# A change to a kernel

A Trainium2 kernel in raw Bass. Each change is traced through the code before it is run; then its result is given, and at the end why.

## The inputs

The reference program's inputs, by name, type and shape:

~~~text
L0_attn_x: float32 [2, 512, 256]
L0_attn_w_qkv: float32 [768, 256]
L0_attn_w_out: float32 [256, 256]
L0_ffn_Wg: float32 [16, 256]
L0_ffn_W1: float32 [16, 176, 256]
L0_ffn_W3: float32 [16, 176, 256]
L0_ffn_W2: float32 [16, 256, 176]
L0_ffn_Ws1: float32 [352, 256]
L0_ffn_Ws3: float32 [352, 256]
L0_ffn_Ws2: float32 [256, 352]
L0_c: float32 [2, 256]
L0_wmod: float32 [256, 1536]
L1_attn_Wq: float32 [256, 256]
L1_attn_bq: float32 [256]
L1_attn_Wk: float32 [16, 256]
L1_attn_bk: float32 [16]
L1_attn_Wv: float32 [16, 256]
L1_attn_bv: float32 [16]
L1_attn_Wo: float32 [256, 256]
L1_attn_bo: float32 [256]
L1_ffn_w12: float32 [8, 256, 256]
L1_ffn_w3: float32 [8, 256, 128]
L1_ffn_router_w: float32 [8, 256]
L1_ffn_expert_bias: float32 [8]
L1_ffn_sw1: float32 [1024, 256]
L1_ffn_sw2: float32 [1024, 256]
L1_ffn_sw3: float32 [256, 1024]
L1_c: float32 [2, 256]
L1_wmod: float32 [256, 1536]
~~~

## The kernel

This version passes the check below. Parts that the changes do not touch are left out, as marked.

~~~python
from contextlib import ExitStack
import numpy as np
import concourse.bass as bass
from concourse import mybir
F32 = mybir.dt.float32
F32R = mybir.dt.float32r
I32 = mybir.dt.int32
ACT = mybir.ActivationFunctionType
ALU = mybir.AluOpType
X = mybir.AxisListType.X
P = 128
B, S, D = 2, 512, 256
KC = D // P
NT = S // P
H, DH = 16, 16
# ... lines 16 to 19 left out
EPS = 1e-5
# ... lines 21 to 33 left out
EXPERTS = [16, 8]
INTER = [176, 128]
SHARED = [352, 1024]
TILES = [-(-(EXPERTS[l] * INTER[l] + SHARED[l]) // P) for l in range(2)]
TW = 2 * D + D
# ... lines 39 to 44 stand in the diff
    ctx = ExitStack()
    with ctx:
        def sb(name, shape, dt=F32):
            return ctx.enter_context(nc.sbuf_tensor(name, shape, dt))
        def sem(name):
            return ctx.enter_context(nc.semaphore(name))
        PS = ctx.enter_context(nc.psum_tensor("PS", [P, 8, 512], F32))
# ... lines 52 to 56 left out
        ident = sb("ident", [P, P])
# ... lines 58 to 64 left out
        tri = sb("tri", [P, 16, 16])
        esel = sb("esel", [P, P + 1])
        ct = sb("ct", [P, 2, KC, B])
        sc = sb("sc", [P, 2, KC, B])
        wmod = [sb(f"wmod{l}", [P, KC, 6 * D]) for l in range(2)]
# ... lines 70 to 76 stand in the diff
        wqkv = [sb(f"wqkv_{n}", [P, KC, 3 * D], F32R) for n in ("hi", "lo")]
        wout = [[sb(f"wout{l}_{n}", [P, OC, D], F32R) for n in ("hi", "lo")] for l in range(2)]
        wq1 = [sb(f"wq1_{n}", [P, KC, D], F32R) for n in ("hi", "lo")]
        wkv1 = sb("wkv1", [P, KC, 2 * DH])
        wg = [sb(f"wg{l}", [P, KC, EXPERTS[l]]) for l in range(2)]
# ... lines 82 to 86 left out
        ebias = sb("ebias", [P, EXPERTS[1]])
        stats = sb("stats", [P, B, NT, 6])
        mv = sb("mv", [P, B, NT, 2])
# ... lines 90 to 95 stand in the diff
        qkR = [sb(f"qk_{n}", [P, 4, S], F32R) for n in ("hi", "lo")]
        qF = w_raw[:, :, :].rearrange("p k n -> p (k n)").rearrange("p (m t) -> p m t", t=S)
# ... lines 98 to 102 left out
        nmx = sb("nmx", [P, UNITS * NT])
# ... lines 104 to 124 stand in the diff
        fwR = [[wqkv[s][:, :, :].rearrange("p k n -> p (k n)")[:, a * TW:(a + 1) * TW] for a in range(2)] for s in range(2)]
        fsel = [sb(f"fsel{s}", [SELK, P], F32R) for s in range(2)]
        gact = [pr[b][:, 0:S] for b in range(B)]
        gu = [pr[b][:, S:2 * S] for b in range(B)]
        hid = [xn[:, 2 * b:2 * b + 2, :].rearrange("p t d -> p (t d)") for b in range(B)]
        hidR = [[qkR[a][:, b, :] for a in range(2)] for b in range(B)]
        in_names = ["ct", "wmod0", "wmod1", "x0", "x1", "wqkv", "ident", "mask", "tri", "esel", "wout0", "wq1",
                    "wkv1", "wout1", "wg0", "wg1", "bq", "bk", "bv", "bo", "ebias"]
        loaded = {n: sem(f"ld_{n}") for n in in_names}
        consts = sem("consts")
        split = sem("split")
        pool_order = sem("pool_order")
        dve_order = sem("dve_order")
        act_order = sem("act_order")
        sc_done = sem("sc_done")
        scb_done = sem("scb_done")
# ... lines 141 to 149 stand in the diff
        qhi = sem("qhi")
        qlo = sem("qlo")
        v_taken = sem("v_taken")
        v1_taken = sem("v1_taken")
        qF_ready = sem("qF_ready")
        scr0_written = [sem(f"scr0_written{m}") for m in range(4)]
        scr1_written = sem("scr1_written")
        q_cleared = sem("q_cleared")
        k1_loaded = sem("k1_loaded")
        o_first = sem("o_first")
        y_ps = sem("y_ps")
        x_new = sem("x_new")
        lg_ps = sem("lg_ps")
        z_ready = sem("z_ready")
        ez_ready = sem("ez_ready")
        cp_ready = sem("cp_ready")
        cT_ps = sem("cT_ps")
        cT_ready = sem("cT_ready")
        out_written = sem("out_written")
        at = []
        for l in range(2):
            at.append({n: sem(f"at{l}_{n}") for n in (
                "qk0", "qk1", "qk2", "qk3", "s", "mxd", "mt", "mhi", "mlo", "mw0", "mw1", "st", "p", "vs", "o", "oe", "den",
                "rd", "od", "oh", "ol")})
# ... lines 174 to 190 stand in the diff
            load("tri", tri[:, :, :], io["tri"])
            load("esel", esel[:, :], io["esel"])
# ... lines 193 to 298 left out
        def _(pool):
            order = [0]
            def then(ins):
                order[0] += 1
                ins.then_inc(pool_order, 1)
                pool.wait_ge(pool_order, order[0])
# ... lines 305 to 325 left out
            def ge(s, value):
                if not (isinstance(value, int) and value <= 0):
                    pool.wait_ge(s, value)
# ... lines 329 to 340 left out
            def attention(l):
# ... lines 342 to 351 left out
                for b, (start, end) in enumerate(((2, BQ + 2), (BQ + 2, QUADS))):
                    with pool.Fori(start, end) as g:
# ... lines 354 to 382 stand in the diff
                    for s in range(SLOTS):
                        if s:
                            pool.wait_ge(q_cleared, s)
                        nc.gpsimd.memset(qk[s][ROWS:ROWSM, 0:S].bitcast(F32), 0.0).then_inc(q_cleared, 1)
                    pool.wait_ge(q_cleared, SLOTS)
        @block.tensor
        def _(pe):
            def ge(s, value):
                if not (isinstance(value, int) and value <= 0):
                    pe.wait_ge(s, value)
            PASSES = ((0, 0), (0, 1), (1, 0))
            def product(dst, left, right, chunks, **flags):
                n, total = 0, chunks * len(PASSES)
                for c in range(chunks):
                    for a, b in PASSES:
# ... lines 398 to 405 stand in the diff
                    for k in range(KC):
# ... lines 407 to 414 stand in the diff
                        for k in range(KC):
# ... lines 416 to 424 stand in the diff
                            pe.wait_ge(modT_taken, 2)
# ... lines 426 to 432 stand in the diff
                pe.wait_ge(hl_ready, 2 * b + 2)
# ... lines 434 to 440 stand in the diff
                            lambda a, c: hR[a][:, c, b, :], KC).then_inc(proj, 1)
                for t in range(NT):
# ... lines 443 to 445 left out
                    if t % 2:
                        ins.then_inc(proj, 1)
# ... lines 448 to 502 left out
            def values(l, g, s, b):
                a = at[l]
                u = 4 * g + s
                h = s % 2
                if s == 0:
                    ge(a["oe"], g)
                if l == 0:
                    ge(a["vs"], u + 1)
                ge(a["p"], (l + 1) * (u + 1))
                for kb in range(NT):
                    if l == 0:
                        col, n = kb * KEYS0, min(KEYS0, S - kb * P)
                        v = Vs[s][:, kb, :]
                    else:
                        col, n = START1[kb], S - kb * P
                        v = V1[:, kb, b, :]
                    ins = nc.tensor.matmul(PS[s * VW:(s + 1) * VW, 6, kb * P:kb * P + n], v, pr[h][:, col:col + n],
                                           start=kb == 0, stop=kb == NT - 1, skip_group_check=True,
                                           tile_position=(0, s * VW))
                ins.then_inc(a["o"], 1)
            def denominators(l, g):
# ... lines 524 to 526 left out
                nc.tensor.matmul(PS[:, 7, :], esel[:, 0:P], oF[:, :], start=True, stop=True).then_inc(a["den"], 1)
            def attention(l):
# ... lines 529 to 531 left out
                def second(g, b):
                    for s in range(SLOTS):
                        if s < SLOTS - 1:
                            keys_major(l, g, s + 1, b)
                        elif isinstance(g, int) and g == BQ - 1:
# ... lines 537 to 545 stand in the diff
                first(BQ, 1)
# ... lines 547 to 558 left out
                second(QUADS - 1, 1)
# ... lines 560 to 565 stand in the diff
                pe.wait_ge(split, (2, 4)[l])
                for b in range(B):
                    pe.wait_ge(at[l]["ol"], BQ * (b + 1))
                    for t in range(NT):
                        ins = product(PS[:, 4 + 2 * b + t // 2, (t % 2) * D:(t % 2 + 1) * D],
                                      lambda a, c: oT[b][a][:, c, t * P:(t + 1) * P],
# ... lines 572 to 602 stand in the diff
                                                   hidR[b][a][:, t * P:(t + 1) * P], fwR[s][w][:, 2 * D:],
                                                   start=False, stop=True, skip_group_check=True)
                    ins.then_inc(f["w2"], 1)
                def up(p, s, b):
# ... lines 607 to 617 stand in the diff
                        up(p, s, 0)
                        if s == 1:
                            down(p, 0, 1)
                        elif not (isinstance(p, int) and p == 0):
                            down(p - 1, 1, 1)
# ... lines 623 to 629 stand in the diff
                    up(p, 0, 0)
# ... lines 631 to 634 left out
                else:
# ... lines 636 to 642 stand in the diff
            pe.wait_ge(loaded["wkv1"], 16)
            pe.wait_ge(split, 3)
            for b in range(B):
# ... lines 646 to 649 left out
                for m in range(KC):
                    product(PS[:, m, :], lambda a, c: wq1[a][:, c, m * P:(m + 1) * P],
                            lambda a, c: hR[a][:, c, b, :], KC).then_inc(proj, 1)
# ... lines 653 to 655 left out
                ins.then_inc(proj, 1)
# ... lines 657 to 660 left out
                ins.then_inc(proj, 1)
            pe.wait_ge(k1_loaded, 16 * 2 * B)
            pe.wait_ge(v1_taken, B)
# ... lines 664 to 670 stand in the diff
            def ge(s, value):
                if not (isinstance(value, int) and value <= 0):
# ... lines 673 to 689 stand in the diff
                    if b:
# ... lines 691 to 693 left out
                for i in range(2):
                    act.wait_ge(proj, 6 * b + 4 + i + 1)
                    act.wait_ge(consts, CONSTS)
                    for j in range(2):
                        ins = nc.scalar.activation(
# ... lines 699 to 704 stand in the diff
                nc.scalar.activation(mxT[0][:, b, :], PS[0:H * NT, 6, 0:P], ACT.Copy).then_inc(a["mhi"], 1)
# ... lines 706 to 744 left out
            attention(0)
# ... lines 746 to 779 stand in the diff
            act.wait_ge(act_order, 1)
            for b in range(B):
# ... lines 782 to 784 left out
                for m in range(KC):
                    act.wait_ge(proj, 6 * B + 4 * b + m + 1)
                    nc.scalar.activation(qF[:, m, :], PS[:, m, :], ACT.Identity, bias=bqs[:, m:m + 1], scale=SCALE)\
                        .then_inc(qF_ready, 1)
                act.wait_ge(proj, 6 * B + 4 * b + 3)
                nc.scalar.activation(qF[0:DH, 2, :], PS[0:DH, 2, :], ACT.Identity, bias=bk[:, :]).then_inc(qF_ready, 1)
                for m in range(3):
                    rows = P if m < 2 else DH
# ... lines 793 to 807 stand in the diff
            order = [0]
            def then(ins):
                order[0] += 1
                ins.then_inc(dve_order, 1)
                dve.wait_ge(dve_order, order[0])
            def ge(s, value):
                if not (isinstance(value, int) and value <= 0):
                    dve.wait_ge(s, value)
            tt, ts, stt = nc.vector.tensor_tensor, nc.vector.tensor_scalar, nc.vector.scalar_tensor_tensor
            dve.wait_ge(sc_done, 1)
            nc.vector.tensor_copy(scb[:, :, :], sc[:, :, :, :].rearrange("p l k b -> p (l k b)").unsqueeze(2)
# ... lines 819 to 826 stand in the diff
                    else:
# ... lines 828 to 873 stand in the diff
            then(stt(gabs, g, -1.0, g, ALU.mult, ALU.max))
            then(stt(g, gabs, 0.5, gsign, ALU.max, ALU.mult))
# ... lines 876 to 941 left out
            def add_attention(l):
                for b in range(B):
# ... lines 944 to 950 stand in the diff
                then(tt(Bv, other, own, ALU.is_equal))
                then(tt(Bv, Bv, tril[:, 0:m, 0:m].unsqueeze(1).to_broadcast(shape), ALU.mult))
                then(tt(A, A, Bv, ALU.add))
# ... lines 954 to 1025 stand in the diff
            norm(1)
            router0()
# ... lines 1028 to 1046 left out
def shape_tables():
# ... lines 1048 to 1055 left out
    tri = np.broadcast_to(np.tril(np.ones((16, 16)), -1), (P, 16, 16)).astype(np.float32)
    denominator = (q % VW == DH).astype(np.float32)
    esel = np.concatenate([denominator * (q // VW == np.arange(P)[None, :] // VW), denominator], 1).astype(np.float32)
    sel = []
# ... lines 1060 to 1067 stand in the diff
def chunked_T(w):
    return np.ascontiguousarray(w.T.reshape(KC, P, w.shape[0]))
# ... lines 1070 to 1072 left out
def ffn_tiles(w1, w3, w2, sel):
    tiles = sel.shape[0]
    pad = tiles * P - w1.shape[0]
    w1, w3, w2 = (np.pad(w, ((0, pad), (0, 0))).reshape(tiles, P, D) for w in (w1, w3, w2))
    up = [w.transpose(0, 2, 1).reshape(tiles, KC, P, P).transpose(0, 2, 1, 3).reshape(tiles, P, D) for w in (w1, w3)]
    return np.ascontiguousarray(np.concatenate(up + [w2, sel], 2))
def kernel(**inputs):
# ... lines 1080 to 1082 left out
    tables, sel = shape_tables()
    arrays = {
# ... lines 1085 to 1090 left out
        "wkv1": chunked_T(np.concatenate([i["L1_attn_Wk"], i["L1_attn_Wv"]], 0)),
        "wout1": by_output_rows(i["L1_attn_Wo"]),
# ... lines 1093 to 1104 stand in the diff
    nc = bacc.Bacc("TRN2", target_bir_lowering=False, num_devices=1)
    io = {k: nc.dram_tensor(f"in_{k}", v.shape, F32, kind="ExternalInput").ap() for k, v in arrays.items()}
# ... lines 1107 to 1110 left out
~~~

## The check

Each version is built for the chip and then run in the instruction-level simulator with its race detector on. The run must end, and the outputs must be finite and agree with the reference within bounds. A version can fail by a data race, a semaphore race, a deadlock, NaN or inf, wrong values, a read of memory that it has not written, or a refusal by the build. The simulator fills memory that was never written with NaN and refuses most reads of bytes that still belong to an earlier tile. The race detector takes semaphore waits and drains, with what follows from them, as order. Queue order serves between TensorE's matmuls and transposes, except in the row-tile case below; on another engine it does not order a compute instruction's write after an earlier compute instruction's read, whatever the distance. It also counts as data races, when nothing orders them, two engines on one PSUM bank and 32-partition quadrant, reads included; two matmuls from different row tiles of one tiling mode into one bank and quadrant; and two Pool instructions in which different Q7 cores both read or both write the same 16 partitions, the cores being counted from each operand's start partition. A wait on an engine's compute instruction covers its earlier compute instructions. Most reads of SBUF or PSUM bytes last written under another tensor's name are refused, padding included.

## Change 1, to the kernel above

~~~diff
--- before.py
+++ after.py
@@ -39,6 +39,8 @@
 SELK = 64
 SELW = TW + P
 ONES_ROW = 48
+EARLY = 2
+EU = 2 * EARLY
 CONSTS = 25
 RSQRT_MAGIC = float(0x5F3759DF)
 def build(nc, io, out):
@@ -70,7 +72,7 @@
         modT = sb("modT", [P, 2, 8, B])
         gate = sb("gate", [P, 2, 2, B, D])
         gsign, gabs = (wmod[l][:, :, :].rearrange("p k n -> p (k n)")[:, 0:2 * 2 * B * D] for l in range(2))
-        cmpA, cmpB = (wmod[l][:, :, :].rearrange("p k n -> p (k n)")[:, 0:NT * 16 * 16]
+        cmpA, cmpB = (wmod[l][:, :, :].rearrange("p k n -> p (k n)")[:, 0:B * NT * 16 * 16]
                       .rearrange("p (t a b) -> p t a b", a=16, b=16) for l in range(2))
         w_raw = sb("w_raw", [P, KC, 3 * D])
         w_flat = w_raw[:, :, :].rearrange("p k n -> p (k n)").rearrange("p (c n) -> p c n", n=D)
@@ -90,6 +92,7 @@
         ve = sb("ve", [P, B, NT])
         rs = sb("rs", [P, B, NT])
         nt_ = sb("nt", [P, B, NT])
+        nm = sb("nm", [P, B, NT])
         xn = sb("xn", [P, NT, D])
         hF = sb("hF", [P, KC, B, S])
         hR = [sb(f"h_{n}", [P, KC, B, S], F32R) for n in ("hi", "lo")]
@@ -104,21 +107,21 @@
         mxT = [sb(f"mxT_{n}", [H * NT, B, P], F32R) for n in ("hi", "lo")]
         pr = [sb(f"pr{s}", [P, SPAN1]) for s in range(2)]
         scb = pr[0][:, 0:2 * KC * B * P].rearrange("p (n q) -> p n q", q=P)
-        oF = sb("oF", [P, S])
-        oR = sb("oR", [P, S])
-        oN = sb("oN", [P, S])
+        o_parts = sb("o_parts", [P, 3, S])
+        oF, oR, oN = (o_parts[:, i, :] for i in range(3))
         oT = [[w[:, :, :, :].rearrange("p k b t -> p (k b t)").rearrange("p (c t) -> p c t", t=S) for w in hR],
               [w[:, :, :] for w in qkR]]
         mask_raw = pr[1][:, 0:3 * KEYS0 + 3 * P]
+        xnb = [xn[:, :, :], o_parts[:, 0:2, :].rearrange("p a t -> p (a t)").rearrange("p (t d) -> p t d", d=D)]
         ytmp = xn
-        lg = sb("lg", [P, NT, 16])
-        ez = sb("ez", [P, NT, 16])
-        prob = sb("prob", [P, NT, 16])
-        r4 = [sb(f"r4_{i}", [P, NT]) for i in range(2)]
-        gs = sb("gs", [P, NT, 4])
-        rank = sb("rank", [P, NT, 16])
-        masked = sb("masked", [P, NT, 16])
-        cR = sb("cR", [P, NT, 16], F32R)
+        lg = sb("lg", [P, B * NT, 16])
+        ez = sb("ez", [P, B * NT, 16])
+        prob = sb("prob", [P, B * NT, 16])
+        r4 = [sb(f"r4_{i}", [P, B * NT]) for i in range(2)]
+        gs = sb("gs", [P, B * NT, 4])
+        rank = sb("rank", [P, B * NT, 16])
+        masked = sb("masked", [P, B * NT, 16])
+        cR = sb("cR", [P, B * NT, 16], F32R)
         cparts = sb("cparts", [P, B, NT, SELK])
         cT = sb("cT", [SELK, B, S], F32R)
         fw = [sb(f"fw_raw{s}", [P, SELW]) for s in range(2)]
@@ -141,9 +144,10 @@
         mod_ps = sem("mod_ps")
         modT_taken = sem("modT_taken")
         gate_taken = sem("gate_taken")
-        xn_ready = sem("xn_ready")
+        rs_ready = sem("rs_ready")
+        xn_ready = [sem(f"xn{b}_ready") for b in range(B)]
         xt_ready = sem("xt_ready")
-        h_ready = sem("h_ready")
+        h_ready = [sem(f"h{b}_ready") for b in range(B)]
         hi_ready = sem("hi_ready")
         hl_ready = sem("hl_ready")
         proj = sem("proj")
@@ -174,17 +178,18 @@
         ff = []
         for l in range(2):
             ff.append({n: sem(f"ff{l}_{n}") for n in (
-                "w0", "w1", "hi_w", "split", "g", "u", "c", "silu", "gu", "hid", "hi", "lo", "w2")})
+                "w0", "w1", "hi_w", "split", "g", "u", "c", "silu", "gu", "hid", "hi", "lo", "w2",
+                "early_u", "early_hid", "early_lo")})
         block = ctx.enter_context(nc.Block())
         @block.sync
         def _(sp):
             def load(name, dst, src):
                 sp.dma_start(dst, src).then_inc(loaded[name], 16)
             load("ct", ct[:, :, :, :], io["ct"])
-            load("x0", x[:, 0, :, :], io["x"][0:S, :].rearrange("(t p) d -> p t d", p=P))
+            for b in range(B):
+                load(f"x{b}", x[:, b, :, :], io["x"][b * S:(b + 1) * S, :].rearrange("(t p) d -> p t d", p=P))
             load("wmod0", wmod[0][:, :, :], io["wmod0"].rearrange("(k p) n -> p k n", p=P))
             load("ident", ident[:, :], io["ident"])
-            load("x1", x[:, 1, :, :], io["x"][S:2 * S, :].rearrange("(t p) d -> p t d", p=P))
             load("wqkv", w_raw[:, :, :], io["wqkv"].rearrange("k p n -> p k n"))
             load("mask", mask_raw, io["mask"])
             load("wmod1", wmod[1][:, :, :], io["wmod1"].rearrange("(k p) n -> p k n", p=P))
@@ -354,29 +359,36 @@
                         quad(g, b)
                 out_low(l, B - 1, QUADS - 2)
                 out_low(l, B - 1, QUADS - 1)
-            def split_tile(l, p, s):
+            def weights_low(l, i, s):
                 f = ff[l]
-                pool.wait_ge(f[f"w{s}"], 16 * (p + 1))
-                if not (isinstance(p, int) and p == 0):
-                    pool.wait_ge(f["w2"], 2 * (2 * p + s - 1))
+                if isinstance(i, int) and i < 2:
+                    pool.wait_ge(f[f"w{s}"], 16)
+                    pool.wait_ge(f["hi_w"], i + 1)
+                else:
+                    pool.wait_ge(f["hi_w"], i + 1)
                 nc.gpsimd.tensor_tensor(fsel[s][:, :], fw[s][0:SELK, TW:SELW], zeroR[0:SELK, :].bitcast(F32), ALU.add)
-                nc.gpsimd.tensor_copy(fwR[s][0], fw[s][:, 0:TW]).then_inc(f["hi_w"], 1)
-                pool.wait_ge(f["hi_w"], 2 * p + s + 1)
                 nc.gpsimd.tensor_tensor(fwR[s][1], fw[s][:, 0:TW], fwR[s][0].bitcast(F32), ALU.subtract)\
                     .then_inc(f["split"], 1)
+            def early_unit(l, u, b):
+                f = ff[l]
+                pool.wait_ge(f["early_u"], u + 1)
+                nc.gpsimd.tensor_tensor(hid[b], gact[b], gu[b], ALU.mult).then_inc(f["early_hid"], 1)
+                pool.wait_ge(f["hi"], u + 1)
+                nc.gpsimd.tensor_tensor(hidR[b][1], hid[b], hidR[b][0].bitcast(F32), ALU.subtract)\
+                    .then_inc(f["early_lo"], 1)
             for l in range(2):
                 attention(l)
-                if l == 0:
-                    pool.wait_ge(proj, 6 * B)
-                else:
-                    pool.wait_ge(ff[0]["w2"], 2 * TILES[0])
-                for s in range(2):
-                    split_tile(l, 0, s)
-                with pool.Fori(1, TILES[l] // 2) as p:
+                for i in range(EARLY):
+                    weights_low(l, i, i)
+                for u in range(EU):
+                    early_unit(l, u, u % 2)
+                    if u >= EU - 2:
+                        weights_low(l, u, u % 2)
+                with pool.Fori(EARLY, TILES[l] // 2) as p:
                     for s in range(2):
-                        split_tile(l, p, s)
+                        weights_low(l, 2 * p + s, s)
                 if TILES[l] % 2:
-                    split_tile(l, TILES[l] // 2, 0)
+                    weights_low(l, TILES[l] - 1, 0)
                 if l == 0:
                     pool.wait_ge(at[0]["st"], UNITS)
                     pool.wait_ge(ff[0]["split"], TILES[0])
@@ -398,8 +410,7 @@
                         ins = nc.tensor.matmul(dst, left(a, c), right(b, c), start=n == 0, stop=n == total - 1)
                         n += 1
                 return ins
-            pe.wait_ge(sc_done, 1)
-            for l in range(2):
+            def modulation(l):
                 pe.wait_ge(loaded[f"wmod{l}"], 16)
                 for j in range(8):
                     col = (0, 1, 3, 4)[j // 2] * D + (j % 2) * P
@@ -407,8 +418,7 @@
                         ins = nc.tensor.matmul(PS[:, 7, (l * 8 + j) * B:(l * 8 + j + 1) * B],
                                                wmod[l][:, k, col:col + P], sc[:, l, k, :], start=k == 0, stop=k == KC - 1)
                 ins.then_inc(mod_ps, 1)
-                if l == 0:
-                    pe.wait_ge(scb_done, 1)
+                pe.wait_ge(scb_done, 1)
                 for g in range(2):
                     for b in range(B):
                         col = (2, 5)[g] * D
@@ -416,9 +426,11 @@
                             ins = nc.tensor.matmul(PS[:, 2 * l + g, b * D:(b + 1) * D], scb[:, (l * KC + k) * B + b, :],
                                                    wmod[l][:, k, col:col + D], start=k == 0, stop=k == KC - 1)
                 ins.then_inc(mod_ps, 1)
+            pe.wait_ge(sc_done, 1)
+            modulation(0)
             def norm_transposes(n):
                 for b in range(B):
-                    pe.wait_ge(xn_ready, 2 * n + b + 1)
+                    pe.wait_ge(xn_ready[b], n + 1)
                     if n == 0:
                         pe.wait_ge(loaded["ident"], 16)
                         if b == 1:
@@ -426,7 +438,7 @@
                     for c in range(KC):
                         for t in range(NT):
                             ins = nc.tensor.transpose(PS[:, 4 + 2 * b + c, t * P:(t + 1) * P],
-                                                      xn[:, t, c * P:(c + 1) * P], ident[:, :])
+                                                      xnb[b][:, t, c * P:(c + 1) * P], ident[:, :])
                     ins.then_inc(xt_ready, 1)
             norm_transposes(0)
             for b in range(B):
@@ -434,7 +446,7 @@
                 pe.wait_ge(split, 1)
                 for m in range(4):
                     if b == 0:
-                        pe.wait_ge(gate_taken, 4)
+                        pe.wait_ge(gate_taken, 2)
                     else:
                         pe.wait_ge(qlo, m + 1)
                     product(PS[:, m, :], lambda a, c: wqkv[a][:, c, m * P:(m + 1) * P],
@@ -537,9 +549,9 @@
                             keys_major(l, g + 1, 0, 1)
                         elif not (isinstance(g, int) and g == QUADS - 1):
                             keys_major(l, g + 1, 0, b)
-                        values(l, g, s, b)
                         if s == 0 and not (isinstance(g, int) and g == 0):
                             denominators(l, g - 1)
+                        values(l, g, s, b)
                 first(0, 0)
                 with pe.Fori(1, BQ) as g:
                     first(g, 0)
@@ -560,6 +572,9 @@
                 denominators(l, QUADS - 1)
             pe.wait_ge(qlo, 4 * B)
             pe.wait_ge(v_taken, 2 * B)
+            modulation(1)
+            pe.wait_ge(gate_taken, 4)
+            pe.wait_ge(modT_taken, 4)
             pe.wait_ge(consts, CONSTS)
             attention(0)
             def out_projection(l):
@@ -572,31 +587,35 @@
                                       lambda a, c: wout[l][a][:, c, :], OC)
                         if t % 2:
                             ins.then_inc(y_ps, 1)
-            def router(l):
+            def logits(l):
                 E = EXPERTS[l]
-                n = 2 * l + 1
                 pe.wait_ge(loaded[f"wg{l}"], 16)
                 for b in range(B):
-                    pe.wait_ge(h_ready, 2 * (2 * n + b) + 2)
+                    pe.wait_ge(h_ready[b], 2 * (2 * l + 1) + 2)
+                for b in range(B):
                     for t in range(NT):
                         for c in range(KC):
-                            ins = nc.tensor.matmul(PS[:, 2 * b, t * E:(t + 1) * E], hF[:, c, b, t * P:(t + 1) * P],
-                                                   wg[l][:, c, :], start=c == 0, stop=c == KC - 1)
-                    ins.then_inc(lg_ps, 1)
-                for b in range(B):
-                    pe.wait_ge(cp_ready, 2 * l + b + 1)
+                            ins = nc.tensor.matmul(PS[:, 7, (b * NT + t) * E:(b * NT + t + 1) * E],
+                                                   hF[:, c, b, t * P:(t + 1) * P], wg[l][:, c, :],
+                                                   start=c == 0, stop=c == KC - 1)
+                ins.then_inc(lg_ps, 1)
+            def combine_transposes(l):
+                pe.wait_ge(cp_ready, l + 1)
+                for b in range(B):
                     for t in range(NT):
-                        ins = nc.tensor.transpose(PS[0:SELK, 2 * b + 1, t * P:(t + 1) * P], cparts[:, b, t, :], ident[:, :])
+                        ins = nc.tensor.transpose(PS[0:SELK, 6 + b, t * P:(t + 1) * P], cparts[:, b, t, :], ident[:, :])
                     ins.then_inc(cT_ps, 1)
             def ffn(l):
                 f = ff[l]
                 pe.wait_ge(hl_ready, 2 * (2 * (2 * l + 1) + 1) + 2)
-                pe.wait_ge(cT_ready, 2 * l + 2)
                 for bank in range(4):
                     nc.tensor.matmul(PS[:, bank, :], zeroR[:, :], hR[0][:, 0, 0, :], start=True, stop=True)
                 def down(p, s, b):
                     u = 4 * p + 2 * s + b
-                    ge(f["lo"], u + 1)
+                    if isinstance(u, int) and u < EU:
+                        ge(f["early_lo"], u + 1)
+                    else:
+                        ge(f["lo"], u + 1 - EU)
                     for t in range(NT):
                         for i, (a, w) in enumerate(PASSES):
                             ins = nc.tensor.matmul(PS[:, 2 * b + t // 2, (t % 2) * D:(t % 2 + 1) * D],
@@ -607,11 +626,18 @@
                     u = 4 * p + 2 * s + b
                     if b == 0:
                         ge(f["split"], 2 * p + s + 1)
-                    for i, (name, taken) in enumerate((("g", "silu"), ("u", "gu"))):
-                        ge(f[taken], u)
+                    for i, name in enumerate("gu"):
+                        if i == 0:
+                            ge(f["silu"], u)
+                        elif isinstance(u, int) and u <= EU:
+                            ge(f["early_u"], u)
+                        else:
+                            ge(f["gu"], u - EU)
                         product(PS[:, 4 + i, :], lambda a, c: fwR[s][a][:, i * D + c * P:i * D + (c + 1) * P],
                                 lambda a, c: hR[a][:, c, b, :], KC).then_inc(f[name], 1)
-                    ge(f["hid"], u)
+                    if isinstance(u, int) and u < EU:
+                        return
+                    ge(f["hid"], u - EU)
                     nc.tensor.matmul(PS[:, 6, :], fsel[s][:, :], cT[:, b, :], start=True, stop=True).then_inc(f["c"], 1)
                 def pair(p):
                     for s in range(2):
@@ -623,7 +649,10 @@
                         up(p, s, 1)
                         down(p, s, 0)
                 pair(0)
-                with pe.Fori(1, TILES[l] // 2) as p:
+                combine_transposes(l)
+                pe.wait_ge(cT_ready, 2 * l + 2)
+                pair(1)
+                with pe.Fori(2, TILES[l] // 2) as p:
                     pair(p)
                 p = TILES[l] // 2
                 if TILES[l] % 2:
@@ -636,7 +665,7 @@
                     down(p - 1, 1, 1)
             out_projection(0)
             norm_transposes(1)
-            router(0)
+            logits(0)
             ffn(0)
             norm_transposes(2)
             pe.wait_ge(x_new, 4)
@@ -664,7 +693,7 @@
             attention(1)
             out_projection(1)
             norm_transposes(3)
-            router(1)
+            logits(1)
             ffn(1)
         @block.scalar
         def _(act):
@@ -673,17 +702,31 @@
                     act.wait_ge(s, value)
             act.wait_ge(loaded["ct"], 16)
             nc.scalar.activation(sc[:, :, :, :], ct[:, :, :, :], ACT.Silu).then_inc(sc_done, 1)
-            for l in range(2):
+            def gates(l):
                 act.wait_ge(mod_ps, 2 * l + 2)
                 for g in range(2):
                     nc.scalar.activation(gate[:, l, g, :, :].rearrange("p b d -> p (b d)"), PS[:, 2 * l + g, :],
                                          ACT.Copy, scale=2.0).then_inc(gate_taken, 1)
-            def norm_high(n):
-                for b in range(B):
+            def norm(n):
+                l, j = n // 2, 4 * (n % 2)
+                act.wait_ge(rs_ready, n + 1)
+                for t in range(NT):
+                    ins = nc.scalar.activation(xnb[1][:, t, :], x[:, 1, t, :], ACT.Identity, bias=nm[:, 1, t:t + 1],
+                                               scale=rs[:, 1, t:t + 1])
+                ins.then_inc(xn_ready[1], 1)
+                for b in range(B):
+                    if b:
+                        act.wait_ge(xt_ready, 2 * n + 2)
+                        act.wait_ge(modT_taken, 2 * l + 2)
+                        for c in range(KC):
+                            nc.scalar.activation(hF[:, c, 1, :], PS[:, 6 + c, :], ACT.Identity,
+                                                 bias=modT[:, l, j + c, 1:2], scale=modT[:, l, j + 2 + c, 1:2])\
+                                .then_inc(h_ready[1], 1)
                     for c in range(KC):
-                        act.wait_ge(h_ready, 2 * (2 * n + b) + c + 1)
+                        act.wait_ge(h_ready[b], 2 * n + c + 1)
                         nc.scalar.activation(hR[0][:, c, b, :], hF[:, c, b, :], ACT.Copy).then_inc(hi_ready, 1)
-            norm_high(0)
+            gates(0)
+            norm(0)
             for b in range(B):
                 for m in range(4):
                     act.wait_ge(proj, 6 * b + m + 1)
@@ -699,6 +742,7 @@
                             V[:, 2 * i + j, b * H:(b + 1) * H, 0:DH],
                             PS[:, 4 + 2 * b + i, j * D:(j + 1) * D].rearrange("p (h d) -> p h d", d=DH), ACT.Copy)
                     ins.then_inc(v_taken, 1)
+            gates(1)
             def max_high(l, b):
                 a = at[l]
                 act.wait_ge(a["mt"], b + 1)
@@ -746,34 +790,63 @@
             def combine(l):
                 for b in range(B):
                     act.wait_ge(cT_ps, 2 * l + b + 1)
-                    nc.scalar.activation(cT[:, b, :], PS[0:SELK, 2 * b + 1, :], ACT.Copy).then_inc(cT_ready, 1)
+                    nc.scalar.activation(cT[:, b, :], PS[0:SELK, 6 + b, :], ACT.Copy).then_inc(cT_ready, 1)
+            def weights_high(l, p, s):
+                f = ff[l]
+                i = 2 * p + s
+                ge(f[f"w{s}"], 16 * (p + 1))
+                if isinstance(i, int) and i < 2:
+                    if l:
+                        act.wait_ge(ff[0]["w2"], 2 * TILES[0])
+                else:
+                    ge(f["w2"], 2 * (i - 1))
+                nc.scalar.activation(fwR[s][0], fw[s][:, 0:TW], ACT.Copy).then_inc(f["hi_w"], 1)
             def ffn(l):
                 f = ff[l]
-                def unit(p, s, b):
-                    u = 4 * p + 2 * s + b
+                def silu(u, b):
                     ge(f["g"], u + 1)
-                    ge(f["gu"], u - 1)
                     nc.scalar.activation(gact[b], PS[:, 4, :], ACT.Silu).then_inc(f["silu"], 1)
-                    ge(f["hid"], u + 1)
+                def high(u, b):
                     ge(f["w2"], u - 1)
                     nc.scalar.activation(hidR[b][0], hid[b], ACT.Copy).then_inc(f["hi"], 1)
-                def pair(p):
+                def early_unit(u, b):
+                    ge(f["early_hid"], u - 1)
+                    silu(u, b)
+                    ge(f["u"], u + 1)
+                    nc.scalar.activation(gu[b], PS[:, 5, :], ACT.Copy).then_inc(f["early_u"], 1)
+                    ge(f["early_hid"], u + 1)
+                    high(u, b)
+                def unit(u, b):
+                    if isinstance(u, int) and u < EU + B:
+                        ge(f["early_hid"], u - 1)
+                    else:
+                        ge(f["gu"], u - 1 - EU)
+                    silu(u, b)
+                    ge(f["hid"], u + 1 - EU)
+                    high(u, b)
+                def pair(p, one, following):
                     for s in range(2):
                         for b in range(B):
-                            unit(p, s, b)
-                pair(0)
-                with act.Fori(1, TILES[l] // 2) as p:
-                    pair(p)
+                            one(4 * p + 2 * s + b, b)
+                            if b == 0 and (one is unit or s == 1) and (s == 0 or following):
+                                weights_high(l, p + s, 1 - s)
+                pair(0, early_unit, True)
+                combine(l)
+                pairs = TILES[l] // 2
+                pair(1, unit, True)
+                with act.Fori(2, pairs - 1) as p:
+                    pair(p, unit, True)
+                pair(pairs - 1, unit, TILES[l] % 2)
                 if TILES[l] % 2:
                     for b in range(B):
-                        unit(TILES[l] // 2, 0, b)
-            norm_high(1)
-            for b in range(B):
-                act.wait_ge(z_ready, b + 1)
-                nc.scalar.activation(ez[:, :, :], lg[:, :, :], ACT.Exp).then_inc(ez_ready, 1)
-            combine(0)
+                        unit(4 * pairs + b, b)
+            for i in range(2):
+                weights_high(0, 0, i)
+            norm(1)
+            act.wait_ge(z_ready, 1)
+            nc.scalar.activation(ez[:, :, :], lg[:, :, :], ACT.Exp).then_inc(ez_ready, 1)
             ffn(0)
-            norm_high(2)
+            norm(2)
             act.wait_ge(loaded["bq"], 16)
             act.wait_ge(loaded["bk"], 16)
             nc.scalar.activation(bqs[:, :], bq[:, :], ACT.Copy, scale=SCALE).then_inc(act_order, 1)
@@ -793,15 +866,13 @@
                     act.wait_ge(qF_ready, 3 * b + m + 1)
                     nc.scalar.activation(qkR[0][0:rows, m, :], qF[0:rows, m, :], ACT.Copy).then_inc(qhi, 1)
             attention(1)
-            norm_high(3)
-            for b in range(B):
-                act.wait_ge(lg_ps, B + b + 1)
-                if b:
-                    act.wait_ge(cp_ready, B + 1)
-                nc.scalar.activation(ez[:, :, 0:EXPERTS[1]],
-                                     PS[:, 2 * b, 0:NT * EXPERTS[1]].rearrange("p (t e) -> p t e", e=EXPERTS[1]),
-                                     ACT.Sigmoid).then_inc(ez_ready, 1)
-            combine(1)
+            for i in range(2):
+                weights_high(1, 0, i)
+            norm(3)
+            act.wait_ge(lg_ps, 2)
+            nc.scalar.activation(ez[:, :, 0:EXPERTS[1]],
+                                 PS[:, 7, 0:B * NT * EXPERTS[1]].rearrange("p (t e) -> p t e", e=EXPERTS[1]),
+                                 ACT.Sigmoid).then_inc(ez_ready, 1)
             ffn(1)
         @block.vector
         def _(dve):
@@ -819,8 +890,7 @@
                                   .to_broadcast([P, 2 * KC * B, P]))\
                 .then_inc(scb_done, 1)
             def norm(n):
-                l = n // 2
-                j = 4 * (n % 2)
+                l, j = n // 2, 4 * (n % 2)
                 for b in range(B):
                     if n == 0:
                         dve.wait_ge(loaded[f"x{b}"], 16)
@@ -828,46 +898,49 @@
                         dve.wait_ge(x_new, 2 * (n - 1) + b + 1)
                     for t in range(NT):
                         ins = nc.vector.bn_stats(stats[:, b, t, :], x[:, b, t, :])
-                    then(ins)
+                then(ins)
+                for b in range(B):
                     for t in range(NT):
                         ins = nc.vector.bn_aggr(mv[:, b, t, :], stats[:, b, t, :])
-                    then(ins)
-                    v, r, w = ve[:, b, :], rs[:, b, :], nt_[:, b, :]
-                    then(ts(v, mv[:, b, :, 1], EPS, None, ALU.add))
-                    then(ts(r.bitcast(I32), v.bitcast(I32), 1, None, ALU.logical_shift_right))
-                    then(ts(r.bitcast(I32), r.bitcast(I32), -1.0, RSQRT_MAGIC, ALU.mult, ALU.add))
-                    for _ in range(4):
-                        then(tt(w, r, r, ALU.mult))
-                        then(stt(w, w, -0.5, v, ALU.mult, ALU.mult))
-                        then(stt(r, w, 1.5, r, ALU.add, ALU.mult))
-                    if 2 * n + b:
-                        dve.wait_ge(xt_ready, 2 * n + b)
-                    for t in range(NT):
-                        ins = ts(xn[:, t, :], x[:, b, t, :], mv[:, b, t, 0:1], rs[:, b, t:t + 1], ALU.subtract, ALU.mult)
-                    ins.then_inc(xn_ready, 1)
-                    if 2 * n + b == 0:
-                        modulation()
-                    dve.wait_ge(xt_ready, 2 * n + b + 1)
-                    for c in range(KC):
-                        ts(hF[:, c, b, :], PS[:, 4 + 2 * b + c, :], modT[:, l, j + 2 + c, b:b + 1],
-                           modT[:, l, j + c, b:b + 1], ALU.mult, ALU.add).then_inc(h_ready, 1)
+                then(ins)
+                v, r, w = ve[:, :, :], rs[:, :, :], nt_[:, :, :]
+                then(ts(v, mv[:, :, :, 1], EPS, None, ALU.add))
+                then(ts(r.bitcast(I32), v.bitcast(I32), 1, None, ALU.logical_shift_right))
+                then(ts(r.bitcast(I32), r.bitcast(I32), -1.0, RSQRT_MAGIC, ALU.mult, ALU.add))
+                for _ in range(3):
+                    then(tt(w, r, r, ALU.mult))
+                    then(stt(w, w, -0.5, v, ALU.mult, ALU.mult))
+                    then(stt(r, w, 1.5, r, ALU.add, ALU.mult))
+                stt(nm[:, :, :], mv[:, :, :, 0], -1.0, r, ALU.mult, ALU.mult).then_inc(rs_ready, 1)
+                for t in range(NT):
+                    ins = ts(xnb[0][:, t, :], x[:, 0, t, :], mv[:, 0, t, 0:1], rs[:, 0, t:t + 1], ALU.subtract, ALU.mult)
+                ins.then_inc(xn_ready[0], 1)
+                if n == 0:
+                    modulation(0)
+                dve.wait_ge(xt_ready, 2 * n + 1)
+                for c in range(KC):
+                    ts(hF[:, c, 0, :], PS[:, 4 + c, :], modT[:, l, j + 2 + c, 0:1], modT[:, l, j + c, 0:1],
+                       ALU.mult, ALU.add).then_inc(h_ready[0], 1)
+                for b in range(B):
                     for c in range(KC):
                         dve.wait_ge(hi_ready, 2 * (2 * n + b) + c + 1)
                         tt(hR[1][:, c, b, :], hF[:, c, b, :], hR[0][:, c, b, :].bitcast(F32), ALU.subtract)\
                             .then_inc(hl_ready, 1)
-            def modulation():
-                dve.wait_ge(mod_ps, 3)
-                then(nc.vector.tensor_copy(modT[:, :, :, :].rearrange("p l j b -> p (l j b)"), PS[:, 7, 0:2 * 8 * B]))
+            def modulation(l):
+                dve.wait_ge(mod_ps, 2 * l + 1)
+                then(nc.vector.tensor_copy(modT[:, l, :, :].rearrange("p j b -> p (j b)"),
+                                           PS[:, 7, l * 8 * B:(l + 1) * 8 * B]))
                 for i in range(2):
-                    scales = modT[:, :, 4 * i + 2:4 * i + 4, :]
+                    scales = modT[:, l, 4 * i + 2:4 * i + 4, :]
                     ts(scales, scales, 1.0, None, ALU.add).then_inc(modT_taken, 1)
-                dve.wait_ge(modT_taken, 2)
+                dve.wait_ge(modT_taken, 2 * l + 2)
             norm(0)
             for b in range(B):
                 for m in range(4):
                     dve.wait_ge(qhi, 4 * b + m + 1)
                     stt(qkR[1][:, m, :], PS[:, m, :], SCALE if m < 2 else 1.0, qkR[0][:, m, :].bitcast(F32),
                         ALU.mult, ALU.subtract).then_inc(qlo, 1)
+            modulation(1)
             g = gate[:, :, :, :, :].rearrange("p l g b d -> p (l g b d)")
             dve.wait_ge(gate_taken, 4)
             ts(gsign, g, 0.0, 0.5, ALU.is_ge, ALU.subtract)
@@ -944,7 +1017,7 @@
                     gated(b, l, 0, 4 + 2 * b, y_ps, lambda i: 4 * l + 2 * b + i + 1)
             def ranks(values, k, m, tril):
                 A, Bv = cmpA[:, :, 0:m, 0:m], cmpB[:, :, 0:m, 0:m]
-                shape = [P, NT, m, m]
+                shape = [P, B * NT, m, m]
                 own = values.unsqueeze(3).to_broadcast(shape)
                 other = values.unsqueeze(2).to_broadcast(shape)
                 tt(A, other, own, ALU.is_gt)
@@ -954,72 +1027,69 @@
                 then(nc.vector.tensor_reduce(rank[:, :, 0:m], A, X, ALU.add))
                 then(ts(rank[:, :, 0:m], rank[:, :, 0:m], float(k), None, ALU.is_lt))
                 return rank[:, :, 0:m]
-            def combine_parts(b, c, E):
+            def combine_parts(c, E):
+                rows = cparts[:, :, :, :].rearrange("p b t k -> p (b t) k")
                 then(nc.vector.tensor_copy(cR[:, :, 0:E], c))
                 hi = cR[:, :, 0:E].bitcast(F32)
-                nc.vector.tensor_copy(cparts[:, b, :, 0:E], hi)
-                tt(cparts[:, b, :, 16:16 + E], c, hi, ALU.subtract).then_inc(cp_ready, 1)
+                nc.vector.tensor_copy(rows[:, :, 0:E], hi)
+                tt(rows[:, :, 16:16 + E], c, hi, ALU.subtract).then_inc(cp_ready, 1)
             def router0():
-                E, G = EXPERTS[0], 4
+                E, G, T = EXPERTS[0], 4, B * NT
                 dve.wait_ge(loaded["tri"], 16)
-                for b in range(B):
-                    dve.wait_ge(lg_ps, b + 1)
-                    raw = PS[:, 2 * b, 0:NT * E].rearrange("p (t e) -> p t e", e=E)
-                    then(nc.vector.tensor_reduce(r4[0][:, :], raw, X, ALU.max))
-                    tt(lg[:, :, :], raw, r4[0][:, :].unsqueeze(2).to_broadcast([P, NT, E]), ALU.subtract)\
-                        .then_inc(z_ready, 1)
-                    dve.wait_ge(ez_ready, b + 1)
-                    then(nc.vector.tensor_reduce(r4[1][:, :], ez[:, :, :], X, ALU.add))
-                    then(nc.vector.reciprocal(r4[1][:, :], r4[1][:, :]))
-                    then(tt(prob[:, :, :], ez[:, :, :], r4[1][:, :].unsqueeze(2).to_broadcast([P, NT, E]), ALU.mult))
-                    then(nc.vector.tensor_reduce(gs[:, :, :], prob[:, :, :].rearrange("p t (g e) -> p t g e", e=E // G),
-                                                 X, ALU.max))
-                    chosen = ranks(gs[:, :, :], 2, G, tri)
-                    spread = chosen.unsqueeze(3).to_broadcast([P, NT, G, E // G])
-                    m4 = masked[:, :, :].rearrange("p t (g e) -> p t g e", e=E // G)
-                    p4 = prob[:, :, :].rearrange("p t (g e) -> p t g e", e=E // G)
-                    then(tt(m4, p4, spread, ALU.mult))
-                    then(tt(m4, m4, spread, ALU.add))
-                    then(ts(masked[:, :, :], masked[:, :, :], -1.0, None, ALU.add))
-                    chosen = ranks(masked[:, :, :], 4, E, tri)
-                    then(tt(masked[:, :, :], prob[:, :, :], chosen, ALU.mult))
-                    combine_parts(b, masked[:, :, :], E)
+                dve.wait_ge(lg_ps, 1)
+                raw = PS[:, 7, 0:T * E].rearrange("p (t e) -> p t e", e=E)
+                then(nc.vector.tensor_reduce(r4[0][:, :], raw, X, ALU.max))
+                tt(lg[:, :, :], raw, r4[0][:, :].unsqueeze(2).to_broadcast([P, T, E]), ALU.subtract).then_inc(z_ready, 1)
+                dve.wait_ge(ez_ready, 1)
+                then(nc.vector.tensor_reduce(r4[1][:, :], ez[:, :, :], X, ALU.add))
+                then(nc.vector.reciprocal(r4[1][:, :], r4[1][:, :]))
+                then(tt(prob[:, :, :], ez[:, :, :], r4[1][:, :].unsqueeze(2).to_broadcast([P, T, E]), ALU.mult))
+                p4 = prob[:, :, :].rearrange("p t (g e) -> p t g e", e=E // G)
+                then(nc.vector.tensor_reduce(gs[:, :, :], p4, X, ALU.max))
+                chosen = ranks(gs[:, :, :], 2, G, tri)
+                spread = chosen.unsqueeze(3).to_broadcast([P, T, G, E // G])
+                m4 = masked[:, :, :].rearrange("p t (g e) -> p t g e", e=E // G)
+                then(tt(m4, p4, spread, ALU.mult))
+                then(tt(m4, m4, spread, ALU.add))
+                then(ts(masked[:, :, :], masked[:, :, :], -1.0, None, ALU.add))
+                chosen = ranks(masked[:, :, :], 4, E, tri)
+                then(tt(masked[:, :, :], prob[:, :, :], chosen, ALU.mult))
+                combine_parts(masked[:, :, :], E)
             def router1():
-                E = EXPERTS[1]
+                E, T = EXPERTS[1], B * NT
                 dve.wait_ge(loaded["ebias"], 16)
-                for b in range(B):
-                    dve.wait_ge(ez_ready, B + b + 1)
-                    s = ez[:, :, 0:E]
-                    then(tt(masked[:, :, 0:E], s, ebias[:, :].unsqueeze(1).to_broadcast([P, NT, E]), ALU.add))
-                    chosen = ranks(masked[:, :, 0:E], 2, E, tri)
-                    then(tt(prob[:, :, 0:E], s, chosen, ALU.mult))
-                    then(nc.vector.tensor_reduce(r4[0][:, :], prob[:, :, 0:E], X, ALU.add))
-                    then(ts(r4[0][:, :], r4[0][:, :], 1e-9, None, ALU.add))
-                    then(nc.vector.reciprocal(r4[0][:, :], r4[0][:, :]))
-                    then(tt(masked[:, :, 0:E], prob[:, :, 0:E], r4[0][:, :].unsqueeze(2).to_broadcast([P, NT, E]), ALU.mult))
-                    combine_parts(b, masked[:, :, 0:E], E)
+                dve.wait_ge(ez_ready, 2)
+                s = ez[:, :, 0:E]
+                then(tt(masked[:, :, 0:E], s, ebias[:, :].unsqueeze(1).to_broadcast([P, T, E]), ALU.add))
+                chosen = ranks(masked[:, :, 0:E], 2, E, tri)
+                then(tt(prob[:, :, 0:E], s, chosen, ALU.mult))
+                then(nc.vector.tensor_reduce(r4[0][:, :], prob[:, :, 0:E], X, ALU.add))
+                then(ts(r4[0][:, :], r4[0][:, :], 1e-9, None, ALU.add))
+                then(nc.vector.reciprocal(r4[0][:, :], r4[0][:, :]))
+                then(tt(masked[:, :, 0:E], prob[:, :, 0:E], r4[0][:, :].unsqueeze(2).to_broadcast([P, T, E]), ALU.mult))
+                combine_parts(masked[:, :, 0:E], E)
             def ffn(l):
                 f = ff[l]
-                def unit(p, s, b):
-                    u = 4 * p + 2 * s + b
+                def unit(u, b):
+                    n = u + 1 - EU
                     ge(f["silu"], u + 1)
                     ge(f["u"], u + 1)
                     tt(gu[b], gact[b], PS[:, 5, :], ALU.mult).then_inc(f["gu"], 1)
-                    ge(f["gu"], u + 1)
-                    ge(f["c"], u + 1)
+                    ge(f["gu"], n)
+                    ge(f["c"], n)
                     tt(hid[b], gu[b], PS[:, 6, :], ALU.mult).then_inc(f["hid"], 1)
                     ge(f["hi"], u + 1)
                     tt(hidR[b][1], hid[b], hidR[b][0].bitcast(F32), ALU.subtract).then_inc(f["lo"], 1)
                 def pair(p):
                     for s in range(2):
                         for b in range(B):
-                            unit(p, s, b)
-                pair(0)
-                with dve.Fori(1, TILES[l] // 2) as p:
+                            unit(4 * p + 2 * s + b, b)
+                pair(1)
+                with dve.Fori(2, TILES[l] // 2) as p:
                     pair(p)
                 if TILES[l] % 2:
                     for b in range(B):
-                        unit(TILES[l] // 2, 0, b)
+                        unit(4 * (TILES[l] // 2) + b, b)
                 for b in range(B):
                     gated(b, l, 1, 2 * b, f["w2"], lambda i: 2 * TILES[l])
             add_attention(0)
@@ -1060,8 +1130,8 @@
     for l in range(2):
         s = np.zeros((TILES[l], P, P), np.float32)
         for row in range(EXPERTS[l] * INTER[l] + SHARED[l]):
-            e = row // INTER[l]
-            for k in ((e, 16 + e) if e < EXPERTS[l] else (ONES_ROW,)):
+            e = (row - SHARED[l]) // INTER[l]
+            for k in ((e, 16 + e) if row >= SHARED[l] else (ONES_ROW,)):
                 s[row // P, k, row % P] = 1.0
         sel.append(s)
     return {"ident": np.eye(P, dtype=np.float32), "mask": mask, "tri": np.ascontiguousarray(tri), "esel": esel}, sel
@@ -1093,12 +1163,12 @@
         "wg0": chunked_T(i["L0_ffn_Wg"]), "wg1": chunked_T(i["L1_ffn_router_w"]),
         "bq": np.ascontiguousarray(i["L1_attn_bq"].reshape(KC, P).T), "bk": i["L1_attn_bk"].reshape(DH, 1),
         "bv": i["L1_attn_bv"], "bo": i["L1_attn_bo"], "ebias": i["L1_ffn_expert_bias"],
-        "ffn0": ffn_tiles(np.concatenate([i["L0_ffn_W1"].reshape(-1, D), i["L0_ffn_Ws1"]], 0),
-                          np.concatenate([i["L0_ffn_W3"].reshape(-1, D), i["L0_ffn_Ws3"]], 0),
-                          np.concatenate([i["L0_ffn_W2"].transpose(0, 2, 1).reshape(-1, D), i["L0_ffn_Ws2"].T], 0), sel[0]),
-        "ffn1": ffn_tiles(np.concatenate([i["L1_ffn_w12"][:, :INTER[1]].reshape(-1, D), i["L1_ffn_sw1"]], 0),
-                          np.concatenate([i["L1_ffn_w12"][:, INTER[1]:].reshape(-1, D), i["L1_ffn_sw2"]], 0),
-                          np.concatenate([i["L1_ffn_w3"].transpose(0, 2, 1).reshape(-1, D), i["L1_ffn_sw3"].T], 0), sel[1]),
+        "ffn0": ffn_tiles(np.concatenate([i["L0_ffn_Ws1"], i["L0_ffn_W1"].reshape(-1, D)], 0),
+                          np.concatenate([i["L0_ffn_Ws3"], i["L0_ffn_W3"].reshape(-1, D)], 0),
+                          np.concatenate([i["L0_ffn_Ws2"].T, i["L0_ffn_W2"].transpose(0, 2, 1).reshape(-1, D)], 0), sel[0]),
+        "ffn1": ffn_tiles(np.concatenate([i["L1_ffn_sw1"], i["L1_ffn_w12"][:, :INTER[1]].reshape(-1, D)], 0),
+                          np.concatenate([i["L1_ffn_sw2"], i["L1_ffn_w12"][:, INTER[1]:].reshape(-1, D)], 0),
+                          np.concatenate([i["L1_ffn_sw3"].T, i["L1_ffn_w3"].transpose(0, 2, 1).reshape(-1, D)], 0), sel[1]),
     }
     arrays.update(tables)
     arrays = {k: np.ascontiguousarray(v) for k, v in arrays.items()}
~~~

### Trace

1. Inventory of the diff.
- EARLY=2 and EU=4 are added. cmpA/cmpB grow to B*NT*256, and `nm` is added. oF, oR, oN become slices of `o_parts`, and `xnb[1]` is its first two. The router tiles double in size.
- Semaphores: rs_ready is new, xn_ready and h_ready become per batch, and early_u, early_hid, early_lo are new.
- x1 is loaded earlier.
- Pool: split_tile becomes weights_low plus early_unit.
- PE: modulation is split into two calls, gate_taken 4 becomes 2, and denominators precedes values. Logits go to bank 7 and combine transposes to banks 6/7, after pair(0).
- ACT: gates is split, norm takes over batch 1, and weights_high and the early units are added.
- DVE: norm handles both batches with three Newton steps, routers handle both batches, and units start at 4.
- Host: shared rows come first in the weights and in sel.

2. Sizes. cmpA needs 2*4*256=2048 of the 2*1536=3072 words in wmod. `xnb[1]` is 2*512=1024 = 4*256 words. The router tiles and nm add under 2 KiB. The full SBUF total cannot be formed from the printed lines, and the growth is small. New semaphores: about nine. The printed names stay below the 256 on the core, of which some are reserved.

3. Start-up. PE modulation(0) writes bank 7 (mod_ps 1), then banks 0,1 (mod_ps 2). DVE copies bank 7 at mod_ps>=1 and raises modT_taken to 2. Does the batch 1 transpose into bank 7 meet that copy? `pe.wait_ge(modT_taken, 2)` under `b == 1` closes it. ACT gates(0) reads banks 0,1, and QKV waits gate_taken 2. Banks 2,3 had no earlier user.

4. modulation(1) follows qlo 8 and v_taken 4, so banks 2, 3 and 7 are free. DVE reads bank 7 at mod_ps>=3 while PE writes 2,3; the banks differ. ACT reads 2,3 at mod_ps 4. PE waits gate_taken 4 and modT_taken 4 before attention. Could gsign/gabs overwrite wmod while PE reads it? `dve.wait_ge(gate_taken, 4)` implies mod_ps 4. scb sits in pr[0]; ACT's attention follows gates(1) in its code and that has waited for mod_ps 4.

5. norm(n). nm = (mean*-1)*rs, and ACT computes x*rs+nm, the same normalisation. The magic seed is off by a few percent; three Newton steps give about 1e-3, 1e-6, then fp32 rounding, so the fourth is not needed.
The stats, aggr and rs chains each have `then`. nm carries rs_ready, and rs finished before it. The next norm overwrites rs/nm only after DVE has waited hi_ready, which ACT raises behind its reads.

6. The removed wait `xt_ready, 2*n + b`: does DVE now overwrite xn under PE? Batch 0's transposes of norm n-1 were waited by `xt_ready, 2*n + 1` inside that norm, and batch 1 no longer uses xn. xnb[1] overlaps oF/oR. Before norm(1), rs_ready follows gated, which waits y_ps, and PE waited all `ol`, so attention's users are done. Before attention(1) ACT waited xt_ready 6. Whether a left-out constant fill touches oF is not visible.

7. hF for batch 1: ACT waits xt_ready 2n+2 and modT_taken, and reads banks 6,7 with modT shift j+c and scale j+2+c, matching DVE's. DVE reads hF[1] after hi_ready, which comes behind that write. The V projection of batch 1 waits hl_ready 4, so banks 6,7 are read out first.

8. Logits. PE waits h_ready[b] >= 4 (l=0) or 8 (l=1) for both b before writing bank 7, columns 0..127 or 0..63. The groups are sequential, each finished before the next start, so clearing bits loses nothing. DVE (l=0) or ACT (l=1) reads bank 7, then cp_ready gates the transposes into banks 6,7. Counts are lg_ps 1,2; ez_ready 1,2; cp_ready 1,2; cT_ps 1..4. All match.

9. Pair 0 by hand. PE issues up u0, up u1, down u0, up u2, down u1, up u3, down u2. up u1 needs silu 1 and early_u 1. ACT does silu, the copy of bank 5 to gu, waits early_hid, then high. Pool multiplies, waits hi, subtracts and raises early_lo.
Pool's write of hid[0] for u2 must follow its own read in u0's subtract, which queue order does not give. early_u 3 needs u>=3, and up u2 lies behind down u0, which waited early_lo 1. Closed. u3 closes likewise through down u1 and early_lo 2.

10. Weight ring. ACT writes tiles 0,1 before norm(1). After u2 it writes tile 2, waiting w2 >= 2 (down u0,u1). down u1 needs early_lo 2, already possible, so no cycle. Pool does early u2, then weights_low(2) at hi_w 3, then early u3, then weights_low(3) at hi_w 4. Tile 3 is written after unit 4 and needs w2 4, that is down u3, which PE issues after up u4. up u4 needs split 3, silu 4 and early_u 4, plus cT.
Unit 4 on ACT needs hid 1, and DVE needs c 1; these are reachable before tile 3. up u6 needs split 4, after ACT's tile 3. No circle.
The fsel rewrite is behind hi_w and so behind w2.

11. Hand-over. DVE u4 writes gu[0] after silu 5, for which ACT waited early_hid 3: Pool's u2 multiply is done. Its hid[0] write waits c 1, which PE issues after down u2 (early_lo 3), so Pool's subtract is done. u5 uses early_hid 4 and, through down u3, early_lo 4. hidR[0][1] waits hi 5, which waited w2 3. For u6, ACT waits gu 1, PE gu 2 and hid 2. All agree.

12. Middle and last trips. At p=5, s=0 writes tile 11 at w2 20, and s=1 writes tile 12 at w2 22, which is down u21, issued after up u22. Each is reachable. TILES = 25 and 16. For l=0 pair 11 writes tiles 23 and 24; for l=1 pair 7 writes 15 only. Pool covers 4..23 and 24, or 4..15. For l=1 ACT waits `ff[0]["w2"], 50` before overwriting wqkv; Pool follows hi_w.

13. Early tiles skip the selection. Rows 0..255 are shared in both layers (352, 1024). sel gives the ones row for row < SHARED and (row-SHARED)//INTER otherwise, matching the concatenation.

14. combine_transposes sits between down u2 and up u4. ACT reaches combine(l) after early unit 3 and tile 2, needing w2 2, already issued. Bank 6's first c matmul follows cT_ready. Accumulators 0..3 are untouched by it. The zeroing of banks 0..3 follows attention's chain.

15. denominators(g-1) before values(g,0): values already waits oe >= g at s==0, and that wait concerns the same quad's copy. The waits inside denominators are left out, so its full set cannot be checked. A dependence on values(g,0) would be odd, since quad g-1 is finished.

16. Weighing. No printed line gives a race, cycle or wrong value. The riskiest new access is Pool and DVE sharing hid; it is closed by `ge(f["early_lo"], u + 1)` in down, ahead of each c matmul. What remains is the o_parts alias and denominators, where lines are left out. The forecast is a pass.

Verdict before the run: it passes the check (chance of passing: 80 in 100).

### Result

The version passed the check.

## Why change 1 passed

A near version failed with a data race:

~~~text
PsumBankConflict: PSUM bank conflict (core 0): Activation READ(PS) and the earlier PE WRITE(PS) both use PSUM bank 7, partitions 0-31, and nothing orders them: the earlier instruction is PE instruction #930 and engine Activation is only synchronized with PE instructions through #922.
Prior Instruction I-2015 :  PE Matmult out=[dt.float32@PS_set+3632:[[4096, 128], [1, 16]]] in=[dt.float32@wg0_set+16:[[32, 128], [1, 16]], dt.float32@hF_set+1408:[[2048, 128], [1, 128]]] start_tensor_calc=False stop_tensor_calc=True tile_size=(128, 128) tile_position=(0, 0) 
[cut]
~~~

From that version to this one:

~~~diff
--- before.py
+++ after.py
@@ -593,4 +593,5 @@
                 for b in range(B):
                     pe.wait_ge(h_ready[b], 2 * (2 * l + 1) + 2)
+                for b in range(B):
                     for t in range(NT):
                         for c in range(KC):
~~~

The easiest place to break is bank 7 in `logits`. Batch 1's norm transposes fill banks 6 and 7, and ACT now reads them with `PS[:, 6 + c, :]`, raising `h_ready[1]` with each read. `logits` then writes `PS[:, 7, (b * NT + t) * E:...]`, for batch 0 too. At `l` = 0 it first waits for both `h_ready[b]` to reach 2·1+2 = 4, so ACT's `c` = 1 read of bank 7 is complete.

The near version lacks the second `for b in range(B):`, so batch 0's matmuls start after `h_ready[0]` alone. Its message fits: output offset 3632 = 7·512 + 48 is bank 7, `t` = 3, and the `hF` offset 1408 = 1024 + 3·128 is `c` = 1, batch 0. That is the eighth logit matmul, #930. ACT is ordered only through #922, exactly eight earlier, likely the last batch 1 transpose behind `xt_ready`. The ACT read is likely the `c` = 1 activation; the message cuts its name.

The deciding rule, in the message and the PSUM page, is that two engines may not use one bank and quadrant unordered, reads included. By the code, the early logits could also overwrite transposed data that ACT still needs.

On a chip. No chip run of this version is shown, and a pass in the simulator leaves that open.

The trace in hindsight. The forecast was right. Step 8 decided it: "PE waits h_ready[b] >= 4 (l=0) or 8 (l=1) for both b before writing bank 7". It did not say which access this orders; step 7 had named ACT's read of banks 6,7, but the two were never joined, and step 16 ranked the sharing of `hid` as riskiest. Steps 2, 6 and 15 rested on left-out lines: the space total, a possible fill of `oF`, and the waits inside `denominators`. The pass settles these doubts for the build and simulator only.

To carry over. When a norm's PSUM reads are divided between engines and a later product reuses one of those banks, check that its first write, for any batch, waits for the reader of every batch's data in that bank.
